# A change to a kernel

A Trainium2 kernel in raw Bass. Each change is traced through the code before it is run; then its result is given, and at the end why.

## The inputs

From the reference program:

~~~python
kernel_name = 'mk_conv_preact_d2_conv_nchw32_r4_d6d470'
~~~

The reference program's inputs, by name, type and shape:

~~~text
x: float32 [8, 32, 64, 64]
L0_conv_W_ih_f: float32 [64, 32]
L0_conv_W_hh_f: float32 [64, 16]
L0_conv_b_ih_f: float32 [64]
L0_conv_b_hh_f: float32 [64]
L0_conv_W_ih_b: float32 [64, 32]
L0_conv_W_hh_b: float32 [64, 16]
L0_conv_b_ih_b: float32 [64]
L0_conv_b_hh_b: float32 [64]
L0_conv_W_lin: float32 [32, 32]
L0_conv_b_lin: float32 [32]
L1_conv_conv_w: float32 [32, 32, 3, 3]
L1_conv_conv_b: float32 [32]
L1_conv_offx_dw_w: float32 [32, 1, 3, 3]
L1_conv_offx_dw_b: float32 [32]
L1_conv_offx_bn_g: float32 [32]
L1_conv_offx_bn_b: float32 [32]
L1_conv_offx_pw_w: float32 [9, 32, 1, 1]
L1_conv_offx_pw_b: float32 [9]
L1_conv_offy_dw_w: float32 [32, 1, 3, 3]
L1_conv_offy_dw_b: float32 [32]
L1_conv_offy_bn_g: float32 [32]
L1_conv_offy_bn_b: float32 [32]
L1_conv_offy_pw_w: float32 [9, 32, 1, 1]
L1_conv_offy_pw_b: float32 [9]
L1_conv_dscx_w: float32 [32, 32, 9]
L1_conv_dscy_w: float32 [32, 32, 9]
L1_conv_fus_w: float32 [32, 96, 1, 1]
L1_conv_fus_bn_g: float32 [32]
L1_conv_fus_bn_b: float32 [32]
~~~

## The kernel

This version passes the check below. Parts that the changes do not touch are left out, as marked.

~~~python
import concourse.bass as bass
from concourse import mybir
from contextlib import ExitStack
F32 = mybir.dt.float32
BF16 = mybir.dt.bfloat16
P = 128
Q = 4
C = 32
S = 64
PIX = S * S
L = 2 * PIX
HID = 16
K = 9
SEQ = 2 * S
DQ = Q * HID
GROUP = 4
NG = S // GROUP
ROWS = 8
CH = ROWS * S
NCH = L // CH
PAD = S + 2
PARTS = 3
ONE_ROW = 3 * C + PARTS * K
NROW = ONE_ROW + 2
HROWS = ROWS // 2
SL = HROWS * S
NSEL = Q * 4 + 2
GN_EPS = 1e-5
BN_EPS = 1e-5
GN1, GN2, BN, BNF = range(4)
(V_BLIN, V_CONVB, V_FG, V_FB, V_G1, V_G2) = range(6)
V_DWB, V_BNG, V_BNB, V_PWB = 6, 8, 10, 12
NVEC = 14
def build(nc, x, wx, whh, wlin, gate_bias, gate_ind, cw, fus, dsc, dwd, pw, dm, vec, avg, sel, pos, out):
    ACT = mybir.ActivationFunctionType
    ALU = mybir.AluOpType
    AX = mybir.AxisListType
    ds = bass.ds
    ctx = ExitStack()
    with ctx:
        def sb(name, shape, dt=F32):
            return ctx.enter_context(nc.sbuf_tensor(name, shape, dt))
        def sem(name):
            return ctx.enter_context(nc.semaphore(name))
# ... lines 45 to 49 left out
        wc = sb("wc", [P, 2, K * C])
# ... lines 51 to 53 left out
        pws = sb("pws", [P, 2, C])
        y8 = sb("y8", [P, 2, HROWS, Q, C])
        stats = sb("stats", [P, NCH, 6])
        small = sb("small", [P, 41])
# ... lines 58 to 61 left out
        psum = ctx.enter_context(nc.psum_tensor("psum", [P, 8 * CH], F32))
        ps = [psum[:, i * CH:(i + 1) * CH] for i in range(8)]
        xv = xs[:, :].rearrange("p (b f t) -> p b f t", b=2, f=S)
        xg = img[:, 0:L].rearrange("p (b f t) -> p b f t", b=2, f=S)
# ... lines 66 to 69 left out
        o = 0
        def region(n):
            nonlocal o
            o += n
            return wide[:, o - n:o]
        wx_s = region(2 * 4 * DQ).rearrange("p (d g m) -> p d g m", d=2, g=4)
        whh_s = region(4 * P).rearrange("p (g m) -> p g m", g=4)
        wlin_s = region(P)
        gb_f = region(2 * P)[0:12, :].rearrange("p (a m) -> p a m", a=2)
        gb_r = region(P)[0:12, :]
        gb_1 = region(P // 2)[0:12, :].bitcast(BF16)
        gb_2 = region(P // 2)[0:12, :].bitcast(BF16)
        gb_f32 = region(P // 2)
        gb_b = gb_f32.bitcast(BF16)
        gi_f32 = region(2 * GROUP * S)
        gi_b = gi_f32.bitcast(BF16)
        cells = region(2 * 5 * S).rearrange("p (b g n) -> p b g n", b=2, g=5)
        prod = region(2 * 2 * S).rearrange("p (b n) -> p b n", b=2)
        tc_ = region(2 * S).rearrange("p (b n) -> p b n", b=2)
        hst = region(2 * GROUP * SEQ).rearrange("p (s n) -> p s n", s=2 * GROUP)
        xst = region(2 * 2 * GROUP * SEQ).rearrange("p (s d f n) -> p s d f n", s=2, d=2, f=GROUP)
        dsc_s = region(2 * K * P)[0:C, :].rearrange("p (a k m) -> p a k m", a=2, k=K)
        f23_s = region(3 * C)[0:C, :].rearrange("p (a m) -> p a m", a=3)
        assert o <= 2 * L
        h_x = wide[:, 0:L]
        h_y = wide[:, L:2 * L]
        hxv = h_x.rearrange("p (b h w) -> p b h w", b=2, h=S)
        hyv = h_y.rearrange("p (b h w) -> p b h w", b=2, h=S)
        hv = (hxv, hyv)
        o = 0
        wm8 = region(2 * 2 * Q * C).rearrange("p (a e q n) -> p a e q n", a=2, e=2, q=Q)
        wcv = wc[:, :, :].rearrange("p a (k o) -> p a k o", k=K)
        xc = region(2 * SL).rearrange("p (a n) -> p a n", a=2)
        vt = region(2 * 4 * Q * SL).rearrange("p (a k q n) -> p a k q n", a=2, k=4, q=Q)
        v8 = region(2 * 2 * SL).rearrange("p (a q n) -> p a q n", a=2, q=2)
        yt = region(2 * Q * HROWS * P).rearrange("p (a q r m) -> p a q r m", a=2, q=Q, r=HROWS)
        oc = region(SL).bitcast(BF16).rearrange("p (a n) -> p a n", a=2)
        assert o <= 2 * L
        fin = h_y
        of = offs[:, :].bitcast(F32)
        stats_y = of[:, 0:2 * NCH * 6].rearrange("p (n s) -> p n s", s=6)
        cw_s = of[:, 0:K * P].rearrange("p (k m) -> p k m", k=K)
        cwf = of[:, K * P:2 * K * P].rearrange("p (k m) -> p k m", k=K)
        fus_s = of[:, 2 * K * P:2 * K * P + P]
        dmask = seq[0:ONE_ROW + 1, L:L + ONE_ROW + 1].bitcast(BF16).rearrange("p (a n) -> p a n", a=2)
        dwd_s = of[:, L // 2:L // 2 + 2 * K * C].rearrange("p (a k m) -> p a k m", a=2, k=K)
        stats_hy = of[:, L // 2 + 2 * K * C:L // 2 + 2 * K * C + NCH * 6].rearrange("p (n s) -> p n s", s=6)
        ob = [offs[:, a * L:(a + 1) * L] for a in range(2)]
        x_in = [sem(f"x_in{n}") for n in range(4)]; lstm_in = sem("lstm_in"); conv_in = sem("conv_in"); misc_in = sem("misc_in")
        pos_in = sem("pos_in"); dmask_in = sem("dmask_in"); act_turn = sem("act_turn"); stored = sem("stored"); stored_pool = sem("stored_pool")
        mean_in = sem("mean_in"); mean_out = sem("mean_out"); dev_in = sem("dev_in")
        var_out = sem("var_out"); sqrt_in = sem("sqrt_in"); sqrt_out = sem("sqrt_out")
        norm_done = sem("norm_done"); link = sem("link")
        xg_ready = sem("xg_ready"); gb_ready = sem("gb_ready"); gb_zero = sem("gb_zero"); halved = sem("halved")
        gates_ready = [sem(f"gates_ready{b}") for b in range(2)]
        sig_ready = [sem(f"sig_ready{b}") for b in range(2)]
        prod_ready = [sem(f"prod_ready{b}") for b in range(2)]
        c_ready = [sem(f"c_ready{b}") for b in range(2)]
        tc_ready = [sem(f"tc_ready{b}") for b in range(2)]
        h_ready = [sem(f"h_ready{b}") for b in range(2)]
        xst_ready = sem("xst_ready"); x_used = sem("x_used")
        hf_stored = sem("hf_stored"); h_stored = sem("h_stored"); h_last = sem("h_last")
        pool_turn = sem("pool_turn"); pe_turn = sem("pe_turn")
        lin_ready = sem("lin_ready"); x1_ready = sem("x1_ready")
        fuse_mm = sem("fuse_mm"); zeroed = sem("zeroed"); fuse_ev = sem("fuse_ev"); pool_chain = sem("pool_chain")
        pad_zero = sem("pad_zero"); pad_ready = [sem(f"pad_ready{b}") for b in range(2)]
        conv_mm = sem("conv_mm"); conv_ev = sem("conv_ev"); hx_mm = sem("hx_mm"); hx_ev = sem("hx_ev")
        hy_mm = sem("hy_mm"); hy_ev = sem("hy_ev")
        relu_x = sem("relu_x"); relu_y = sem("relu_y")
        off_mm, part1, rest1, part2, rest2, part3 = ([sem(f"{n}{a}") for a in "xy"]
                                                     for n in ("off_mm", "part1", "rest1", "part2", "rest2", "part3"))
        wm_ready = sem("wm_ready")
        xc_ready = sem("xc_ready"); oc_ready = sem("oc_ready"); d_ready = sem("d_ready"); d_read = sem("d_read"); v_ready = sem("v_ready")
        y_ready = sem("y_ready"); y_read_a = sem("y_read_a"); y_read_v = sem("y_read_v"); y8_ready = sem("y8_ready")
        out_ready = sem("out_ready"); out_read = sem("out_read"); fin_relu = sem("fin_relu"); fin_ready = sem("fin_ready")
        def pad_rows(b, row, dy, dx, n):
            return pad[:, b, ds(row + dy, n), dx:dx + S]
        def stream_gates(b, j):
            c0 = (4 * (j // GROUP) + 2 * b) * CH
            return psum[:, c0:c0 + 2 * CH].rearrange("p (g f t) -> p g f t", g=4, f=GROUP)[:, :, j % GROUP]
        UNROLL = 2 * GROUP
        ACT_UNROLL = 2 * UNROLL
        HATS = 9
        def hat_tile(par, i):
            return v8[:, par, :, :] if i == 8 else vt[:, par, i // 2, 2 * (i % 2):2 * (i % 2) + 2, :]
        USES, Y8_USE = 10, 4
        USE_BANK = (0, 1, 2, 0, 1, 2, 0, 1, 2, 1)
        USE_FREE = (-3, 0, -1, 1, 2, 3, 4, 5, 6, 8)
        def hat_use(i):
            return i if i < Y8_USE else i + 1
        Y_BANK, O_BANK = (3, 4, 5, 6), 7
        NORM_BANK = 7
        KINDS = 3
        ROUNDS = 4
        RC = NCH // ROUNDS
        block = ctx.enter_context(nc.Block())
        def load_x(queue, n, qs):
            b, rows = n // 2, slice((n % 2) * S // 2, (n % 2 + 1) * S // 2)
            for q in qs:
                queue.dma_start(xv[C * q:C * q + C, b, rows], x[2 * q + b, :, rows, :]).then_inc(x_in[n], 16)
        def store_out(queue, c, qs, landed):
            b, h0 = c // 4, 16 * (c % 4)
            for q in qs:
                queue.dma_start(out[2 * q + b, :, h0:h0 + 16, :],
                                fin.rearrange("p (b h w) -> p b h w", b=2, h=S)[C * q:C * q + C, b, h0:h0 + 16]
                                ).then_inc(landed, 16)
        @block.sync
        def _(sp):
# ... lines 178 to 186 left out
            for a in range(2):
                sp.dma_start(ob[a][ONE_ROW + 1:ONE_ROW + 2, :], pos.bitcast(BF16)).then_inc(pos_in, 16)
            for c in range(8):
                sp.wait_ge(fin_ready, c + 1)
                store_out(sp, c, (0, 1), stored)
            sp.wait_ge(stored, 16 * 8 * 2)
        @block.gpsimd
        def _(pool):
            chain = [0]
            def step(ins):
                chain[0] += 1
                ins.then_inc(pool_chain, 1)
                pool.wait_ge(pool_chain, chain[0])
            nc.gpsimd.memset(gi_f32, 0.0)
            nc.gpsimd.memset(gb_f32, 0.0).then_inc(gb_zero, 1)
            nc.gpsimd.memset(cells, 0.0)
            nc.gpsimd.memset(hst, 0.0).then_inc(zeroed, 1)
            nc.gpsimd.nop().then_inc(h_stored, 2)
            def stage_x(rows, rows_b, par):
                nc.gpsimd.tensor_copy(xst[:, par, 0].rearrange("p f (b t) -> p f b t", b=2),
                                      xg[:, :, rows, :].rearrange("p b f t -> p f b t"))
                nc.gpsimd.tensor_copy(xst[:, par, 1, ::-1].rearrange("p f (b t) -> p f b t", b=2),
                                      xg[:, :, rows_b, :].rearrange("p b f t -> p f b t")).then_inc(xst_ready, 1)
            def store_h(rows, rows_b, par, count, stores, staged):
                for b in range(2):
                    pool.wait_ge(h_ready[b], count)
                pool.wait_ge(xst_ready, staged)
                pool.sem_inc(pool_turn, 1)
                tile = hst[:, par * GROUP:(par + 1) * GROUP]
                nc.gpsimd.tensor_copy(hall[0:DQ, rows].rearrange("p f b t -> p f (b t)"), tile[0:DQ]).then_inc(hf_stored, 1)
                pool.wait_ge(hf_stored, stores)
                pool.sem_inc(pool_turn, 1)
                nc.gpsimd.tensor_copy(hall[DQ:P, rows_b].rearrange("p f b t -> p f (b t)"), tile[DQ:P, ::-1]
                                      ).then_inc(h_stored, 1)
            def halve(w, by):
                return nc.gpsimd.tensor_scalar(w, w, by, 1.0, ALU.mult, ALU.mult)
            pool.wait_ge(lstm_in, 16 * 5)
            pool.sem_inc(pool_turn, 1)
            halve(wx_s[:, :, 1:4, :], 0.5)
            halve(whh_s[:, 0, :], 0.5)
            halve(whh_s[:, 1:4, :], 0.25)
            halve(wlin_s, 0.5).then_inc(halved, 1)
            pool.wait_ge(xst_ready, 1)
            stage_x(ds(GROUP, GROUP), ds(S - 2 * GROUP, GROUP), 1)
            with pool.Fori(0, NG // 2 - 1) as it:
                for par in range(2):
                    pool.wait_ge(x_used, it * 2 + (par + 1))
                    pool.wait_ge(h_stored, it * 2 + (par + 2))
                    pool.sem_inc(pool_turn, 1)
                    stage_x(ds(it * (2 * GROUP) + (par + 2) * GROUP, GROUP),
                            ds(it * (-2 * GROUP) + (S - (par + 3) * GROUP), GROUP), par)
                    store_h(ds(it * (2 * GROUP) + par * GROUP, GROUP),
                            ds(it * (-2 * GROUP) + (S - (par + 1) * GROUP), GROUP), par,
                            it * (2 * GROUP) + ((par + 1) * GROUP + 1), it * 2 + (par + 1), it * 2 + (par + 3))
            store_h(ds(S - 2 * GROUP, GROUP), ds(GROUP, GROUP), 0, S - GROUP + 1, NG - 1, NG)
            pool.wait_ge(h_stored, 2 + NG - 1)
            pool.wait_ge(x_used, NG)
            nc.gpsimd.memset(pad[:, :, 0:PAD:PAD - 1, :], 0.0).then_inc(pad_zero, 1)
            nc.gpsimd.memset(pad[:, :, 1:1 + S, 0:PAD:PAD - 1], 0.0).then_inc(pad_zero, 1)
            for a in range(2):
                pool.wait_ge(off_mm[a], 2 * ROUNDS)
            step(nc.gpsimd.memset(wm8, 0.0))
            for a in range(2):
                for q in range(Q):
                    s_ = slice(C * q, C * q + C)
                    last = nc.gpsimd.tensor_copy(wm8[s_, a, q % 2, q, :], wcv[s_, a, 8, :])
            last.then_inc(wm_ready, 1)
            pool.wait_ge(wm_ready, 1)
            def chunk(a, b, r, g, fresh):
                for par in range(2):
                    if not fresh:
                        pool.wait_ge(d_ready, r * (2 * HATS) + (2 * HATS * g + HATS * par - HATS))
                    r4 = ds(r * ROWS + (1 + HROWS * par), HROWS)
                    src = pad[:, b, r4, 1:1 + S] if a == 0 else pad[:, b, 1:1 + S, r4].rearrange("p h w -> p w h")
                    nc.gpsimd.tensor_copy(oc[0:NROW, par, :], offs[0:NROW, ds(r * CH + (a * L + b * PIX + par * SL), SL)]
                                          ).then_inc(oc_ready, 1)
                    nc.gpsimd.tensor_copy(xc[:, par, :].rearrange("p (r n) -> p r n", r=HROWS), src).then_inc(xc_ready, 1)
            pool.wait_ge(pos_in, 32)
            for a in range(2):
                pool.wait_ge(part3[a], 2 * ROUNDS)
            for a in range(2):
                for b in range(2):
                    g0 = a * NCH + b * 8
                    if g0 == 0:
                        chunk(a, b, 0, 0, True)
                    if g0 == NCH:
                        pool.wait_ge(y8_ready, 2 * NCH)
                        step(nc.gpsimd.tensor_copy(wc[:, 0, :], wc[:, 1, :]))
                        step(nc.gpsimd.tensor_copy(wm8[:, 0], wm8[:, 1]))
                    with pool.Fori(1 if g0 == 0 else 0, 8) as r:
                        chunk(a, b, r, g0, False)
            for c in range(8):
                pool.wait_ge(fin_ready, c + 1)
                store_out(pool, c, (2, 3), stored_pool)
            pool.wait_ge(stored_pool, 16 * 8 * 2)
        @block.scalar
        def _(act):
            for n in range(4):
                load_x(act, n, (2, 3))
            act.dma_start(vecs[:, :], vec).then_inc(misc_in, 16)
            act.dma_start(avgs[:, :, :], avg).then_inc(misc_in, 16)
            act.dma_start(gb_f, gate_bias).then_inc(lstm_in, 16)
            act.wait_ge(gb_zero, 1)
            act.dma_start(gi_b[0:12, :], gate_ind.bitcast(BF16)).then_inc(lstm_in, 16)
            def norm_sqrt(i, n):
                act.wait_ge(sqrt_in, i + 1)
                nc.scalar.activation(nt[:, 3, 0:n], nt[:, 2, 0:n], ACT.Sqrt).then_inc(sqrt_out, 1)
# ... lines 294 to 304 left out
            def gate_functions(b, j, count):
                act.wait_ge(gates_ready[b], count)
                nc.scalar.activation(cells[:, b, 0:4, :], stream_gates(b, j), ACT.Tanh).then_inc(sig_ready[b], 1)
            def cell_tanh(b, count):
                act.wait_ge(c_ready[b], count)
                nc.scalar.activation(tc_[:, b], cells[:, b, 4, :], ACT.Tanh, scale=0.5).then_inc(tc_ready[b], 1)
            def act_step(j, count):
                for b in range(2):
                    gate_functions(b, j, count)
                    cell_tanh(b, count)
# ... lines 315 to 317 left out
            for a in range(2):
                act.wait_ge(fuse_mm, a + 1)
                nc.scalar.activation(wc[:, a, :], ps[a][:, 0:K * C], ACT.Copy, scale=-1.0).then_inc(fuse_ev, 1)
            act.wait_ge(fuse_mm, 3)
            for n in range(3):
                m = min(4, K - 4 * n) * P
                last = nc.scalar.activation(of[:, K * P + 4 * P * n:K * P + 4 * P * n + m], ps[(2, 3, 6)[n]][:, 0:m], ACT.Copy)
            nc.scalar.activation(cbias, ps[6][:, P:P + 1], ACT.Copy).then_inc(fuse_ev, 1)
            norm_sqrt(GN2, 2)
            act.wait_ge(norm_done, GN2 + 1)
# ... lines 328 to 330 left out
            with act.Fori(0, NCH // 2) as it:
                for par in range(2):
                    act.wait_ge(conv_mm, it * 2 + (par + 1))
                    nc.scalar.activation(acc[:, ds(it * (2 * CH) + par * CH, CH)], ps[par][:, :], ACT.Identity,
                                         bias=cbias[:, 0:1]).then_inc(conv_ev, 1)
                    act.wait_ge(hy_mm, it * 2 + (par + 1))
                    nc.scalar.activation(h_y[:, ds(it * (2 * CH) + par * CH, CH)], ps[4 + par][:, :], ACT.Identity,
                                         bias=vecs[:, V_DWB + 1:V_DWB + 2]).then_inc(hy_ev, 1)
            norm_sqrt(BN, 2)
            def relu_image(b):
                v = h_y[:, b * PIX:(b + 1) * PIX]
                nc.scalar.activation(v, v, ACT.Relu, bias=coef[:, BN, 1, 1:2], scale=coef[:, BN, 0, 1:2]
                                     ).then_inc(relu_y, 1)
            def parts_x(rd):
                for ready, done in ((off_mm[0], part1[0]), (rest1[0], part2[0]), (rest2[0], part3[0])):
                    for n in range(2):
                        act.wait_ge(ready, 2 * rd + n + 1)
                        nc.scalar.activation(ob[0][0:ONE_ROW + 1, (RC * rd + 2 * n) * CH:(RC * rd + 2 * n + 2) * CH],
                                             psum[0:ONE_ROW + 1, 2 * n * CH:(2 * n + 2) * CH], ACT.Identity,
                                             bias=vecs[0:ONE_ROW + 1, V_PWB:V_PWB + 1]).then_inc(done, 1)
            act.wait_ge(norm_done, BN + 1)
            relu_image(0)
            parts_x(0)
            relu_image(1)
            for rd in range(1, ROUNDS):
                parts_x(rd)
            with act.Fori(0, 2 * NCH) as g:
                for par in range(2):
                    act.wait_ge(y_ready, g * (2 * Q) + (par * Q + 1))
                    nc.scalar.activation(yt[:, par, 0, :, :], ps[Y_BANK[0]].rearrange("p (r m) -> p r m", r=HROWS),
                                         ACT.Copy).then_inc(y_read_a, 1)
                    for u in range(USES):
                        if u == Y8_USE:
                            act.wait_ge(y8_ready, g * 2 + (par + 1))
                            nc.scalar.activation(y8[:, par, :, :, :],
                                                 ps[USE_BANK[u]].rearrange("p (r q m) -> p r q m", r=HROWS, q=Q),
                                                 ACT.Copy).then_inc(d_read, 1)
                        else:
                            i = u if u < Y8_USE else u - 1
                            act.wait_ge(d_ready, g * (2 * HATS) + (par * HATS + i + 1))
                            nc.scalar.activation(hat_tile(par, i), ps[USE_BANK[u]].rearrange("p (q n) -> p q n", q=2),
                                                 ACT.Abs).then_inc(d_read, 1)
            norm_sqrt(BNF, 1)
            act.wait_ge(norm_done, BNF + 1)
            for c in range(8):
                v = ds(c * (L // 8), L // 8)
                nc.scalar.activation(fin[:, v], acc[:, v], ACT.Relu, bias=coef[:, BNF, 1, 0:1],
                                     scale=coef[:, BNF, 0, 0:1]).then_inc(fin_relu, 1)
        @block.vector
        def _(dve):
            chain = [0]
            def step(ins):
                chain[0] += 1
                ins.then_inc(link, 1)
                dve.wait_ge(link, chain[0])
            def norm(i, n, eps, gamma, beta):
                v = nc.vector
                m, var = mv[:, 0:n, 0], mv[:, 0:n, 1]
                t = [nt[:, j, 0:n] for j in range(8)]
                sc, sh = coef[:, i, 0, 0:n], coef[:, i, 1, 0:n]
                gm, gv = ps[NORM_BANK][:, 0:n], ps[NORM_BANK][:, 8:8 + n]
                v.tensor_copy(t[0], m).then_inc(mean_in, 1)
                dve.wait_ge(mean_out, i + 1)
                step(v.tensor_copy(t[6], gm))
                step(v.tensor_tensor(t[1], m, t[6], ALU.subtract))
                step(v.tensor_tensor(t[1], t[1], t[1], ALU.mult))
                v.tensor_tensor(t[1], t[1], var, ALU.add).then_inc(dev_in, 1)
                dve.wait_ge(var_out, i + 1)
                v.tensor_scalar(t[2], gv, float(eps), None, ALU.add).then_inc(sqrt_in, 1)
                dve.wait_ge(sqrt_out, i + 1)
                step(v.reciprocal(t[4], t[3]))
                step(v.tensor_tensor(t[5], t[4], t[4], ALU.mult))
                step(v.tensor_tensor(t[5], t[5], t[2], ALU.mult))
                step(v.tensor_scalar(t[5], t[5], -0.5, 1.5, ALU.mult, ALU.add))
                step(v.tensor_tensor(sc, t[4], t[5], ALU.mult))
                if gamma is not None:
                    step(v.tensor_tensor(sc, sc, gamma, ALU.mult))
                step(v.tensor_tensor(t[7], t[6], sc, ALU.mult))
                if beta is None:
                    ins = v.tensor_scalar(sh, t[7], -1.0, None, ALU.mult)
                else:
                    ins = v.tensor_tensor(sh, beta, t[7], ALU.subtract)
                ins.then_inc(norm_done, 1)
                dve.wait_ge(norm_done, i + 1)
            def stats_of(src, b, lo=0, hi=NCH // 2):
                for r in range(lo, hi):
                    n = b * (NCH // 2) + r
                    last = nc.vector.bn_stats(stats[:, n, :], src(b, r))
                return last
            def aggregate(n):
                for j in range(n):
                    k = NCH // n
                    last = nc.vector.bn_aggr(mv[:, j, :], stats[:, j * k:(j + 1) * k, :])
                step(last)
            flat = lambda t: (lambda b, r: t[:, b * PIX + r * CH:b * PIX + (r + 1) * CH])
            for n in range(4):
                dve.wait_ge(x_in[n], 16 * Q)
                last = stats_of(flat(xs), n // 2, (n % 2) * 4, (n % 2) * 4 + 4)
            step(last)
            aggregate(2)
            dve.wait_ge(misc_in, 32)
# ... lines 432 to 435 left out
            dve.wait_ge(gb_zero, 1)
            step(nc.vector.tensor_tensor(gb_r, gb_f[:, 0, :], gb_f[:, 1, :], ALU.add))
            step(nc.vector.tensor_copy(gb_1, gb_r))
            step(nc.vector.scalar_tensor_tensor(gb_r, gb_1, vecs[0:12, V_G1:V_G1 + 1], gb_r, ALU.mult, ALU.add))
            step(nc.vector.tensor_copy(gb_2, gb_r))
            nc.vector.scalar_tensor_tensor(gb_b[0:12, :], gb_2, vecs[0:12, V_G2:V_G2 + 1], gb_r,
                                           ALU.mult, ALU.add).then_inc(gb_ready, 1)
# ... lines 443 to 450 left out
            def cell(b, count):
                dve.wait_ge(sig_ready[b], count)
                nc.vector.scalar_tensor_tensor(prod[:, b].rearrange("p (g n) -> p g n", g=2), cells[:, b, 1:3, :], 1.0,
                                               cells[:, b, 0:5:4, :], ALU.add, ALU.mult).then_inc(prod_ready[b], 1)
                dve.wait_ge(prod_ready[b], count)
                nc.vector.scalar_tensor_tensor(cells[:, b, 4, :], prod[:, b, S:2 * S], 0.5, prod[:, b, 0:S],
                                               ALU.mult, ALU.add).then_inc(c_ready[b], 1)
            def hidden(b, j, count, group=None):
                if group is not None:
                    dve.wait_ge(h_stored, group)
                dve.wait_ge(tc_ready[b], count)
                nc.vector.scalar_tensor_tensor(hst[:, j, b * S:(b + 1) * S], cells[:, b, 3, :], 1.0, tc_[:, b],
                                               ALU.add, ALU.mult).then_inc(h_ready[b], 1)
            def dve_step(j, count, group):
                for b in range(2):
                    cell(b, count)
                    hidden(b, j, count, group if b == 0 and j % GROUP == 0 else None)
# ... lines 468 to 476 left out
            def stats_x1(c):
                dve.wait_ge(x1_ready, 4 + 4 * (c + 1))
                for b in range(2):
                    last = nc.vector.bn_stats(stats[:, b * (NCH // 2) + c, :], flat(xs)(b, c))
                return last
# ... lines 482 to 498 left out
            for n in range(NCH):
                v = h_x[:, n * CH:(n + 1) * CH]
                dve.wait_ge(hx_mm, n + 1)
                nc.vector.tensor_scalar(v, ps[2 + n % 2][:, :], vecs[:, V_DWB:V_DWB + 1], None, ALU.add).then_inc(hx_ev, 1)
                dve.wait_ge(hy_ev, n + 1)
                nc.vector.bn_stats(stats_hy[:, n, :], h_y[:, n * CH:(n + 1) * CH])
# ... lines 505 to 510 left out
            def relu_round(rd):
                v = h_x[:, rd * RC * CH:(rd + 1) * RC * CH]
                step(nc.vector.tensor_scalar(v, v, coef[:, BN, 0, 0:1], coef[:, BN, 1, 0:1], ALU.mult, ALU.add))
                nc.vector.tensor_scalar(v, v, 0.0, None, ALU.max).then_inc(relu_x, 1)
            def parts_y(rd):
                for ready, done in ((off_mm[1], part1[1]), (rest1[1], part2[1]), (rest2[1], part3[1])):
                    for n in range(2):
                        dve.wait_ge(ready, 2 * rd + n + 1)
                        nc.vector.tensor_scalar(ob[1][0:ONE_ROW + 1, (RC * rd + 2 * n) * CH:(RC * rd + 2 * n + 2) * CH],
                                                psum[0:ONE_ROW + 1, (RC + 2 * n) * CH:(RC + 2 * n + 2) * CH],
                                                vecs[0:ONE_ROW + 1, V_PWB + 1:V_PWB + 2], None, ALU.add).then_inc(done, 1)
# ... lines 522 to 527 left out
            def hats(r, g, par, between=None):
                for i in range(HATS):
                    if i in (0, 1, 3):
                        evac_y(r, g, par, (0, 1, 3).index(i) + 1)
                    v = hat_tile(par, i)
                    dve.wait_ge(d_read, r * (2 * USES) + (g * 2 * USES + par * USES + hat_use(i) + 1))
                    nc.vector.tensor_scalar(v, v, 1.0, 1.0, ALU.min, ALU.subtract).then_inc(v_ready, 1)
                    if i == 6 and between is not None:
                        gather(*between)
            def evac_y(r, g, par, q):
                dve.wait_ge(y_ready, r * (2 * Q) + (g * 2 * Q + par * Q + q + 1))
                nc.vector.tensor_copy(yt[:, par, q, :, :], ps[Y_BANK[q]].rearrange("p (r m) -> p r m", r=HROWS)
                                      ).then_inc(y_read_v, 1)
            def sums_of(a, b, r, par):
                r4 = ds(r * ROWS + HROWS * par, HROWS)
                return accv[:, b, r4, :] if a == 0 else accv[:, b, :, r4].rearrange("p h w -> p w h")
            def gather(a, b, r, par, count, before=None):
                dve.wait_ge(out_ready, count)
                if before is not None:
                    dve.wait_ge(out_read, count + 1)
                v = sums_of(a, b, r, par)
                nc.vector.tensor_tensor(v, ps[O_BANK][:, 0:SL].rearrange("p (r n) -> p r n", r=HROWS), v,
                                        ALU.add).then_inc(out_read, 1)
                if before is not None:
                    slot_stats(*before)
            def slot_stats(b, r, par):
                return nc.vector.bn_stats(stats_y[:, ds(r * 2 + (b * NCH + par), 1), :].rearrange("p o s -> p (o s)"),
                                          sums_of(1, b, r, par))
            dve.wait_ge(part3[0], 2 * ROUNDS)
            for a in range(2):
                for b in range(2):
                    g0 = a * NCH + b * 8
                    def chunk(r, rprev, ahead):
                        if ahead:
                            before = (a, b, rprev, 1, r * 2 + 2 * g0, (b, rprev, 0) if a == 1 else None)
                        elif g0:
                            last = (g0 // 8 - 1) % 2
                            before = ((g0 // 8 - 1) // 2, last, 7, 1, 2 * g0, (last, 7, 0) if g0 > NCH else None)
                        else:
                            before = None
                        hats(r, g0, 0, before)
                        hats(r, g0, 1, (a, b, r, 0, r * 2 + (2 * g0 + 1),
                                        None if a == 0 else (b, rprev, 1) if ahead else (0, 7, 1) if b == 1 else None))
# ... lines 571 to 583 left out
        def _(pe):
            mm = nc.tensor.matmul
            def norm_mm(i, n):
                m = avgs[:, 0 if i <= GN2 else 1, :]
                pe.wait_ge(mean_in, i + 1)
                mm(ps[NORM_BANK][:, 0:n], m, nt[:, 0, 0:n], start=True, stop=True).then_inc(mean_out, 1)
                pe.wait_ge(dev_in, i + 1)
                mm(ps[NORM_BANK][:, 8:8 + n], m, nt[:, 1, 0:n], start=True, stop=True).then_inc(var_out, 1)
            pe.wait_ge(misc_in, 32)
            norm_mm(GN1, 2)
# ... lines 594 to 606 left out
            def gates_h(b, j, count):
                pe.wait_ge(h_ready[b], count)
                pe.sem_inc(pe_turn, 1)
                gates = stream_gates(b, j)
                for g in range(4):
                    for d in range(2):
                        half = slice(DQ * d, DQ * d + DQ)
                        last = mm(gates[half, g], whh_s[:, g, half],
                                  hst[:, (j - 1) % UNROLL, b * S:(b + 1) * S], start=False, stop=True,
                                  skip_group_check=True)
                last.then_inc(gates_ready[b], 1)
# ... lines 618 to 623 left out
            def pe_step(j, count, group):
                for b in range(2):
                    gates_h(b, j, count)
                    if group is not None:
                        gates_x(b, j % GROUP, 1 - j // GROUP, group)
# ... lines 629 to 633 left out
            for st in range(UNROLL):
                pe_step(st, S - UNROLL + st + 1, NG if st < GROUP else None)
            def fuse(t):
                for a in range(2):
                    last = mm(ps[a][:, t * C:(t + 1) * C], dsc_s[:, a, t, :], f23_s[:, a, :], start=(t == 0), stop=(t == K - 1))
                    if t == K - 1:
                        last.then_inc(fuse_mm, 1)
                mm(ps[(2, 3, 6)[t // 4]][:, (t % 4) * P:(t % 4 + 1) * P], cw_s[:, t, :], fus_s, start=(t % 4 == 0),
                   stop=(t % 4 == 3))
            pe.wait_ge(conv_in, 16 * 7)
            pe.wait_ge(h_stored, 2 + NG - 1)
            pe.wait_ge(h_last, 1)
            for n in range(NCH):
                pe.wait_ge(x1_ready, 2 * n + 2)
                mm(ps[4 + n % 2], wlin_s, seq[:, n * 4 * SEQ:(n + 1) * 4 * SEQ], start=True, stop=True).then_inc(lin_ready, 1)
                if 1 <= n <= K:
                    fuse(n - 1)
            mm(ps[6][:, P:P + 1], fus_s, vecs[:, V_CONVB:V_CONVB + 1], start=False, stop=True).then_inc(fuse_mm, 1)
            norm_mm(GN2, 2)
            pe.wait_ge(fuse_ev, 3)
            for n in range(NCH):
# ... lines 655 to 661 left out
                for t in range(K):
                    for j in range(KINDS):
                        for q in range(Q):
                            rows, to = slice(C * q, C * q + C), (q + j) % Q
                            w = cwf[rows, t, rows] if j == 0 else dwd_s[rows, j - 1, t, :]
                            last = mm(ps[2 * j + n % 2][C * to:C * to + C, :], w,
                                      pad[rows, b, r0 + t // 3:r0 + t // 3 + ROWS, t % 3:t % 3 + S],
                                      start=(t == 0), stop=(t == K - 1))
# ... lines 670 to 674 left out
            for rd in range(ROUNDS):
# ... lines 676 to 678 left out
                for n in range(RC):
                    if rd > 0 and n % 2 == 0:
                        for a in range(2):
                            pe.wait_ge(part3[a], 2 * rd - 2 + n // 2 + 1)
                    r0 = slice((n0 + n) * ROWS, (n0 + n + 1) * ROWS)
                    for a in range(2):
                        for q in range(Q):
                            at = (q + a + 1) % Q
                            rows = slice(C * at, C * at + C)
                            rhs = hv[0][rows, b, r0, :] if a == 0 else hv[1][rows, b, :, r0].rearrange("p h w -> p w h")
                            last = mm(ps[RC * a + n][C * q:C * q + C, :], pws[rows, a, :], rhs, start=True, stop=True)
                        if n % 2 == 1:
                            last.then_inc(off_mm[a], 1)
                for m, (ready, done) in enumerate(((part1, rest1), (part2, rest2))):
                    for n in range(RC):
                        for a in range(2):
                            if n % 2 == 0:
                                pe.wait_ge(ready[a], 2 * rd + n // 2 + 1)
                            last = mm(ps[RC * a + n][0:ONE_ROW + 1, :], dmask[:, m, :],
                                      ob[a][0:ONE_ROW + 1, (RC * rd + n) * CH:(RC * rd + n + 1) * CH],
                                      start=False, stop=True, skip_group_check=True)
                            if n % 2 == 1:
                                last.then_inc(done[a], 1)
            COLUMN_TILES = [slice(C * j, C * j + C) for j in range(4)]
            def free_bank(s, slots, u):
                if not (isinstance(s, int) and (s + slots) * USES + USE_FREE[u] <= 0):
                    pe.wait_ge(d_read, s * USES + (slots * USES + USE_FREE[u]))
            def dist(s, slots, par, i):
                free_bank(s, slots, hat_use(i))
                bank = ps[USE_BANK[hat_use(i)]]
                for e in range(2):
                    k = 4 * Q + e if i == 8 else 4 * (2 * (i % 2) + e) + i // 2
                    for c in COLUMN_TILES:
                        last = mm(bank[c, e * SL:(e + 1) * SL], sels[:, k, c], oc[0:NROW, par, :],
                                  start=(e == 0), stop=(e == 1))
                last.then_inc(d_ready, 1)
            def project(s, slots, par):
                if not (isinstance(s, int) and s + slots < 1):
                    pe.wait_ge(y_read_a, s + slots)
                    pe.wait_ge(y_read_v, s * (Q - 1) + slots * (Q - 1))
                for r in range(HROWS):
                    for e in range(2):
                        for q in range(Q):
                            c = slice(C * q, C * q + C)
                            last = mm(ps[Y_BANK[q]][S * e:S * e + S, r * P:(r + 1) * P], xc[c, par, r * S:(r + 1) * S],
                                      wcv[c, 0, e:8:2, :], start=(r == 0), stop=(r == HROWS - 1))
                            if e == 1 and r == HROWS - 1:
                                last.then_inc(y_ready, 1)
            def project_last(s, slots, par):
                free_bank(s, slots, Y8_USE)
                for r in range(HROWS):
                    x_r = xc[:, par, r * S:(r + 1) * S]
                    for j, c in enumerate(COLUMN_TILES):
                        half = slice((j % 2) * C, (j % 2) * C + C)
                        last = mm(ps[USE_BANK[Y8_USE]][c, r * P:(r + 1) * P], x_r[:, half], wm8[:, 0, j // 2],
                                  start=(r == 0), stop=(r == HROWS - 1))
                last.then_inc(y8_ready, 1)
            GROUPS = HROWS * 5
            GROUPS_AFTER = (0, 3, 3, 2, 1, 3, 3, 3, 2, 0)
            def product(s, slots, par, group):
                k, r = group // HROWS, group % HROWS
                if group == 0:
                    pe.wait_ge(y_read_a, s + (slots + 1))
                    pe.wait_ge(y_read_v, s * (Q - 1) + (slots + 1) * (Q - 1))
                    pe.wait_ge(out_read, s + (slots + 2))
                if r == 0:
                    pe.wait_ge(v_ready, s * HATS + (slots * HATS + min(2 * k + 2, HATS)))
                    if k == 4:
                        pe.wait_ge(d_read, s * USES + (slots * USES + Y8_USE + 1))
                cols = slice(r * S, (r + 1) * S)
                for q in range(Q):
                    w, v = ((y8[:, par, r, q, :], v8[:, par, q // 2, cols]) if k == 4 else
                            (yt[:, par, q, r, k * C:(k + 1) * C], vt[:, par, k, q, cols]))
                    last = mm(ps[O_BANK][C * q:C * q + C, cols], w, v, start=(group == 0), stop=(group == GROUPS - 1))
                if group == GROUPS - 1:
                    last.then_inc(out_ready, 1)
            def slot(s, slots, par, ahead):
                nslots = 0 if slots is None else slots + 1
                if ahead:
                    pe.wait_ge(xc_ready, s + (nslots + 1))
                    pe.wait_ge(oc_ready, s + (nslots + 1))
                    project(s, nslots, 1 - par)
                for u in range(USES):
                    if ahead and u == Y8_USE:
                        project_last(s, nslots, 1 - par)
                    elif ahead:
                        dist(s, nslots, 1 - par, u if u < Y8_USE else u - 1)
                    if slots is not None:
                        g0 = sum(GROUPS_AFTER[:u])
                        for group in range(g0, g0 + GROUPS_AFTER[u]):
                            product(s, slots, par, group)
            pe.wait_ge(pos_in, 32)
            for a in range(2):
                pe.wait_ge(part3[a], 2 * ROUNDS)
            pe.wait_ge(wm_ready, 1)
            slot(0, None, 1, True)
            with pe.Fori(0, 2 * NCH - 1) as g:
                for par in range(2):
                    slot(g * 2, par, par, True)
            slot(4 * NCH - 2, 0, 0, True)
            slot(4 * NCH - 2, 1, 1, False)
            norm_mm(BNF, 1)
def layout(inputs):
    import numpy as np
    f = np.float32
    g = {k: np.asarray(v) for k, v in inputs.items()}
    order = (2, 0, 1, 3)
    wx = np.zeros((P, 2, 4, DQ), f)
    whh = np.zeros((P, 4, P), f)
    wlin = np.zeros((P, P), f)
    gb = np.zeros((12, 2, P), f)
    for q in range(Q):
        for d, n in enumerate("fb"):
            hid = slice(q * HID, (q + 1) * HID)
            col = slice(d * DQ + q * HID, d * DQ + (q + 1) * HID)
            wih, wh = g[f"L0_conv_W_ih_{n}"], g[f"L0_conv_W_hh_{n}"]
            for j, t in enumerate(order):
                wx[q * 32:(q + 1) * 32, d, j, hid] = wih[t * HID:(t + 1) * HID].T
                whh[col, j, col] = wh[t * HID:(t + 1) * HID].T
# ... lines 798 to 802 left out
    for p in range(PARTS):
        for j in range(4):
            gi[4 * p + j, j * GROUP * S:(j + 1) * GROUP * S] = 1 if j == 0 else 0.5
    cw = np.zeros((P, K, P), f)
    fus = np.zeros((P, P), f)
    fw = g["L1_conv_fus_w"][:, :, 0, 0]
    for q in range(Q):
        s = slice(q * 32, (q + 1) * 32)
        for t in range(9):
            cw[s, t, s] = g["L1_conv_conv_w"][:, :, t // 3, t % 3]
# ... lines 813 to 819 left out
    vec = np.zeros((P, NVEC), f)
    for a, n in enumerate("xy"):
        w = g[f"L1_conv_dsc{n}_w"]
        pww, pwb = g[f"L1_conv_off{n}_pw_w"][:, :, 0, 0], g[f"L1_conv_off{n}_pw_b"]
        for q in range(Q):
            s = slice(q * 32, (q + 1) * 32)
            for k in range(K):
                dsc[:, a, k, s] = w[:, :, k]
# ... lines 828 to 837 left out
    for q in range(Q):
        s = slice(q * 32, (q + 1) * 32)
        vec[s, V_BLIN] = g["L0_conv_b_lin"]
        vec[s, V_CONVB] = g["L1_conv_conv_b"]
# ... lines 842 to 850 left out
    for n in range(NSEL):
        for e in range(2):
            q, k = (n // 4, 2 * (n % 4) + e) if n < 4 * Q else (2 * (n - 4 * Q) + e, 8)
            for p in range(PARTS):
                sel[C * q + p * K + k, n, e * S:(e + 1) * S] = 1
# ... lines 856 to 862 left out
    pos = np.tile(np.arange(S), L // S)[None].astype(f)
# ... lines 864 to 866 left out
def kernel(**inputs):
# ... lines 868 to 873 left out
    for name, a in layout(inputs).items():
        a = _np.ascontiguousarray(a)
        arrays[f"in_{name}_dram"] = a
        args[name] = nc.dram_tensor(f"in_{name}_dram", a.shape, _mybir.dt.from_np(a.dtype), kind="ExternalInput").ap()
    args["fus"] = (args["fus"], args.pop("f23"))
    out = nc.dram_tensor("out_0_dram", (2 * Q, C, S, S), _mybir.dt.float32, kind="ExternalOutput").ap()
# ... lines 880 to 883 left out
~~~

## The check

Each version is built for the chip and then run in the instruction-level simulator with its race detector on. The run must end, and the outputs must be finite and agree with the reference within bounds. A version can fail by a data race, a semaphore race, a deadlock, NaN or inf, wrong values, a read of memory that it has not written, or a refusal by the build. The simulator fills memory that was never written with NaN and refuses most reads of bytes that still belong to an earlier tile.

## Change 1, to the kernel above

~~~diff
--- before.py
+++ after.py
@@ -97,7 +97,6 @@
         hyv = h_y.rearrange("p (b h w) -> p b h w", b=2, h=S)
         hv = (hxv, hyv)
         o = 0
-        wm8 = region(2 * 2 * Q * C).rearrange("p (a e q n) -> p a e q n", a=2, e=2, q=Q)
         wcv = wc[:, :, :].rearrange("p a (k o) -> p a k o", k=K)
         xc = region(2 * SL).rearrange("p (a n) -> p a n", a=2)
         vt = region(2 * 4 * Q * SL).rearrange("p (a k q n) -> p a k q n", a=2, k=4, q=Q)
@@ -138,7 +137,7 @@
         relu_x = sem("relu_x"); relu_y = sem("relu_y")
         off_mm, part1, rest1, part2, rest2, part3 = ([sem(f"{n}{a}") for a in "xy"]
                                                      for n in ("off_mm", "part1", "rest1", "part2", "rest2", "part3"))
-        wm_ready = sem("wm_ready")
+        y8_zero = sem("y8_zero"); y8_half = sem("y8_half")
         xc_ready = sem("xc_ready"); oc_ready = sem("oc_ready"); d_ready = sem("d_ready"); d_read = sem("d_read"); v_ready = sem("v_ready")
         y_ready = sem("y_ready"); y_read_a = sem("y_read_a"); y_read_v = sem("y_read_v"); y8_ready = sem("y8_ready")
         out_ready = sem("out_ready"); out_read = sem("out_read"); fin_relu = sem("fin_relu"); fin_ready = sem("fin_ready")
@@ -152,7 +151,7 @@
         HATS = 9
         def hat_tile(par, i):
             return v8[:, par, :, :] if i == 8 else vt[:, par, i // 2, 2 * (i % 2):2 * (i % 2) + 2, :]
-        USES, Y8_USE = 10, 4
+        USES, Y8_USE = 10, 0
         USE_BANK = (0, 1, 2, 0, 1, 2, 0, 1, 2, 1)
         USE_FREE = (-3, 0, -1, 1, 2, 3, 4, 5, 6, 8)
         def hat_use(i):
@@ -199,6 +198,7 @@
                 pool.wait_ge(pool_chain, chain[0])
             nc.gpsimd.memset(gi_f32, 0.0)
             nc.gpsimd.memset(gb_f32, 0.0).then_inc(gb_zero, 1)
+            nc.gpsimd.memset(y8[:, :, :, :, :], 0.0).then_inc(y8_zero, 1)
             nc.gpsimd.memset(cells, 0.0)
             nc.gpsimd.memset(hst, 0.0).then_inc(zeroed, 1)
             nc.gpsimd.nop().then_inc(h_stored, 2)
@@ -245,13 +245,6 @@
             nc.gpsimd.memset(pad[:, :, 1:1 + S, 0:PAD:PAD - 1], 0.0).then_inc(pad_zero, 1)
             for a in range(2):
                 pool.wait_ge(off_mm[a], 2 * ROUNDS)
-            step(nc.gpsimd.memset(wm8, 0.0))
-            for a in range(2):
-                for q in range(Q):
-                    s_ = slice(C * q, C * q + C)
-                    last = nc.gpsimd.tensor_copy(wm8[s_, a, q % 2, q, :], wcv[s_, a, 8, :])
-            last.then_inc(wm_ready, 1)
-            pool.wait_ge(wm_ready, 1)
             def chunk(a, b, r, g, fresh):
                 for par in range(2):
                     if not fresh:
@@ -272,7 +265,6 @@
                     if g0 == NCH:
                         pool.wait_ge(y8_ready, 2 * NCH)
                         step(nc.gpsimd.tensor_copy(wc[:, 0, :], wc[:, 1, :]))
-                        step(nc.gpsimd.tensor_copy(wm8[:, 0], wm8[:, 1]))
                     with pool.Fori(1 if g0 == 0 else 0, 8) as r:
                         chunk(a, b, r, g0, False)
             for c in range(8):
@@ -354,22 +346,24 @@
             relu_image(1)
             for rd in range(1, ROUNDS):
                 parts_x(rd)
+            act.wait_ge(y8_zero, 1)
             with act.Fori(0, 2 * NCH) as g:
                 for par in range(2):
-                    act.wait_ge(y_ready, g * (2 * Q) + (par * Q + 1))
-                    nc.scalar.activation(yt[:, par, 0, :, :], ps[Y_BANK[0]].rearrange("p (r m) -> p r m", r=HROWS),
-                                         ACT.Copy).then_inc(y_read_a, 1)
-                    for u in range(USES):
-                        if u == Y8_USE:
-                            act.wait_ge(y8_ready, g * 2 + (par + 1))
-                            nc.scalar.activation(y8[:, par, :, :, :],
-                                                 ps[USE_BANK[u]].rearrange("p (r q m) -> p r q m", r=HROWS, q=Q),
-                                                 ACT.Copy).then_inc(d_read, 1)
-                        else:
-                            i = u if u < Y8_USE else u - 1
-                            act.wait_ge(d_ready, g * (2 * HATS) + (par * HATS + i + 1))
-                            nc.scalar.activation(hat_tile(par, i), ps[USE_BANK[u]].rearrange("p (q n) -> p q n", q=2),
-                                                 ACT.Abs).then_inc(d_read, 1)
+                    act.wait_ge(y8_ready, g * 2 + (par + 1))
+                    for e in range(2):
+                        half = slice(S * e, S * e + S)
+                        last = nc.scalar.activation(y8[half, par, :, e:Q:2, :],
+                                                    ps[USE_BANK[Y8_USE]][half, 0:2 * HROWS * C].rearrange(
+                                                        "p (r q m) -> p r q m", r=HROWS, q=2), ACT.Copy)
+                    last.then_inc(d_read, 1)
+                    for i in range(HATS):
+                        act.wait_ge(d_ready, g * (2 * HATS) + (par * HATS + i + 1))
+                        nc.scalar.activation(hat_tile(par, i), ps[USE_BANK[hat_use(i)]].rearrange("p (q n) -> p q n", q=2),
+                                             ACT.Abs).then_inc(d_read, 1)
+                        if i == 0:
+                            act.wait_ge(y_ready, g * (2 * Q) + (par * Q + 1))
+                            nc.scalar.activation(yt[:, par, 0, :, :], ps[Y_BANK[0]].rearrange("p (r m) -> p r m", r=HROWS),
+                                                 ACT.Copy).then_inc(y_read_a, 1)
             norm_sqrt(BNF, 1)
             act.wait_ge(norm_done, BNF + 1)
             for c in range(8):
@@ -716,7 +710,19 @@
                 if not (isinstance(s, int) and s + slots < 1):
                     pe.wait_ge(y_read_a, s + slots)
                     pe.wait_ge(y_read_v, s * (Q - 1) + slots * (Q - 1))
+                free_bank(s, slots, Y8_USE)
                 for r in range(HROWS):
+                    pair = (0, 1) if r < 2 else (2, 3)
+                    if r == 2:
+                        pe.wait_ge(y8_half, s + (slots + 1))
+                    for r8 in (r * 2 % HROWS, r * 2 % HROWS + 1):
+                        for q in pair:
+                            c, e = slice(C * q, C * q + C), q % 2
+                            at = (2 * r8 + q // 2) * C
+                            last = mm(ps[USE_BANK[Y8_USE]][S * e:S * e + S, at:at + C], xc[c, par, r8 * S:(r8 + 1) * S],
+                                      wcv[c, 0, 8, :], start=(r8 == 0 and q < 2), stop=True, skip_group_check=True)
+                        if r8 == HROWS - 1:
+                            last.then_inc(y8_half if r < 2 else y8_ready, 1)
                     for e in range(2):
                         for q in range(Q):
                             c = slice(C * q, C * q + C)
@@ -724,17 +730,8 @@
                                       wcv[c, 0, e:8:2, :], start=(r == 0), stop=(r == HROWS - 1))
                             if e == 1 and r == HROWS - 1:
                                 last.then_inc(y_ready, 1)
-            def project_last(s, slots, par):
-                free_bank(s, slots, Y8_USE)
-                for r in range(HROWS):
-                    x_r = xc[:, par, r * S:(r + 1) * S]
-                    for j, c in enumerate(COLUMN_TILES):
-                        half = slice((j % 2) * C, (j % 2) * C + C)
-                        last = mm(ps[USE_BANK[Y8_USE]][c, r * P:(r + 1) * P], x_r[:, half], wm8[:, 0, j // 2],
-                                  start=(r == 0), stop=(r == HROWS - 1))
-                last.then_inc(y8_ready, 1)
             GROUPS = HROWS * 5
-            GROUPS_AFTER = (0, 3, 3, 2, 1, 3, 3, 3, 2, 0)
+            GROUPS_AFTER = (0, 2, 2, 3, 2, 3, 2, 3, 3, 0)
             def product(s, slots, par, group):
                 k, r = group // HROWS, group % HROWS
                 if group == 0:
@@ -759,10 +756,8 @@
                     pe.wait_ge(oc_ready, s + (nslots + 1))
                     project(s, nslots, 1 - par)
                 for u in range(USES):
-                    if ahead and u == Y8_USE:
-                        project_last(s, nslots, 1 - par)
-                    elif ahead:
-                        dist(s, nslots, 1 - par, u if u < Y8_USE else u - 1)
+                    if ahead and u != Y8_USE:
+                        dist(s, nslots, 1 - par, u - 1)
                     if slots is not None:
                         g0 = sum(GROUPS_AFTER[:u])
                         for group in range(g0, g0 + GROUPS_AFTER[u]):
@@ -770,7 +765,6 @@
             pe.wait_ge(pos_in, 32)
             for a in range(2):
                 pe.wait_ge(part3[a], 2 * ROUNDS)
-            pe.wait_ge(wm_ready, 1)
             slot(0, None, 1, True)
             with pe.Fori(0, 2 * NCH - 1) as g:
                 for par in range(2):
~~~

### Trace

1. Hunks in order.
 - `wm8` leaves `wide`, so `xc`, `vt`, `v8`, `yt` and `oc` move down 512 columns.
 - `wm_ready` is replaced by `y8_zero` and `y8_half`.
 - `Y8_USE` goes from 4 to 0, which renumbers `hat_use` and the bank uses.
 - Pool zeroes `y8` at the start. Its build of `wm8` and the `wm8` switch at `g0 == NCH` go.
 - ACT evacuates `y8` in two 64-partition halves first, and `yt` after hat 0.
 - PE folds the eighth-tap projection into `project` (bank 0, `xc`, `wcv[c, 0, 8, :]`). `project_last` and PE's `wm_ready` wait go.
 - `GROUPS_AFTER` changes, and `dist` takes `u - 1`.

2. Layout. `xc` is 0:512, `vt` 512:8704, `v8` to 9728, `yt` to 13824, `oc` to 14080, below 2L = 16384. These lie over `h_x` and `h_y`. Does anything write them before the offset matmuls have read the images? Pool still waits `off_mm[a]` for 8 on both and `part3[a]` before its first `chunk`. ACT and DVE write `vt` and `yt` only after PE signals that follow those matmuls. Sound.

3. Bank uses with `Y8_USE = 0`: banks are 0,1,2,0,1,2,0,1,2,1. Use 0 needs the previous slot's use 6, count 7 - 10 = -3. Use 1 needs use 9: 0. Use 2 needs use 8: -1. Use 3 needs use 0: 1. Uses 4 to 8 give 2 to 6, and use 9 needs use 7: 8. All equal `USE_FREE`. ACT increments `d_read` once for y8 and then for hats 0 to 8, so hat i has count i + 2, which is DVE's `hat_use(i) + 1`. The product's k = 4 wait becomes count 1, the y8 read. The numbering holds.

4. Eighth projection. r = 0 takes r8 = 0,1; r = 1 takes 2,3; r = 2 takes 0,1; r = 3 takes 2,3. Quarters 0,1 go first, then 2,3. Output is 64 x 32 from `xc[c]` 32 x 64 and `wcv` 32 x 32. The column offset is (2*r8 + q//2)*32, at most 224, so 256 columns of the bank. `start` is true only at r8 = 0 for q = 0 (partitions 0:64) and q = 1 (64:128). These clear the bits of each half once, and every later column is written once onto a clear bit, so it overwrites. Values are right.

5. Could two row tiles meet in one bank and quadrant? q = 0 and q = 1 write different quadrants. q = 2 shares quadrants with q = 0. The Trainium skill's page on PSUM reports a collision for different row tiles of one bank and quadrant. `pe.wait_ge(y8_half, s + (slots + 1))` stands before the q = 2,3 pair. The first trip wants 1 and the increment at r = 1 has been issued; a trip for slot 31 wants 32 after 32 increments. No self-deadlock, and the pairs are separated.

6. ACT's copy: source `[half, 0:256]` as (r, 2, m), target `y8[half, par, :, e:Q:2, :]`, so element q//2 of half e lands on q = e + 2*(q//2). This matches the bank. The old `wm8` gave zeros where q % 2 differed from e; those zeros now come from Pool's memset of the dedicated `y8`. ACT waits `y8_zero`, and PE reads after `d_read`, so the zeros are ordered too. The memset covers a whole contiguous tensor. Only the second half copy increments; ACT is strict FIFO per the skill and the increment comes with the later instruction.

7. Reuse of `y8[:, par]`: slot n+2's `y8_ready` is issued after `slot(n)` has issued all products of slot n, and matmuls complete in program order per the TensorE page. The group sum is 0+2+2+3+2+3+2+3+3+0 = 20 = `GROUPS`. No product is lost.

8. Can the new order lock? `project` for slot n+1 needs `d_read` of 10(n+1) - 3, which are ACT reads of slot n, whose distances were all issued in the previous `slot` call. ACT's `yt` read after hat 0 needs `y_ready` of slot n, issued before those distances. DVE's `gather` of slot n-1 after hat 6 needs products issued before use 9. No cycle appears.

9. Waits attached to the moved increment: who uses `y8_ready`? ACT, and Pool at `g0 == NCH`: `pool.wait_ge(y8_ready, 2 * NCH)` then `step(nc.gpsimd.tensor_copy(wc[:, 0, :], wc[:, 1, :]))`. Direction 0 has 2 x 8 x 2 = 32 slots, numbered 0 to 31, and 2*NCH = 32, so the wait is met by slot 31's increment. Before the change `project_last` followed `project`, so that increment followed every read of `wc[:, 0]` in slot 31.

10. Now, for slot 31 at r = 3, PE issues r8 = 2,3 for q = 2,3, and the last does `then_inc(y8_half if r < 2 else y8_ready, 1)`. After it, in the same trip, come eight matmuls, e = 0,1 and q = 0..3, reading `wcv[c, 0, e:8:2, :]`. `wcv` is a view of `wc`, so these read taps 0 to 7 of `wc[:, 0, :]`, which Pool's copy overwrites. Does another wait cover them?

11. Pool's preceding waits: the last chunk of b = 1 (g = 8, r = 7, par = 1) waits `d_ready` for 7*18 + 144 + 9 - 9 = 270, the distances of slots 0 to 29. It then stages slot 31's `oc` and `xc`, and waits `y8_ready` for 32. `y_ready`, which the last four of those eight matmuls raise, is never awaited by Pool, nor is `d_ready` for slot 31 before the copy. PE waits for nothing from Pool between the y8 increment and the eight reads. Read and write are unordered on every schedule, and the tail matmuls are issued right behind the increment that releases Pool.

12. Weighing. Bank numbering, zero halves, bits and deadlock hold. Left-out lines of the preparation do not touch this point. The certain fault is Pool's switch of `wc[:, 0, :]` at the change of direction, released by an increment that now precedes the last reads of the old weights. Wrong values could follow on some timing, but the race detector should meet the unordered pair first. Forecast: a data race on `wc` between PE and Pool.

Verdict before the run: it fails with a data race (chance of passing: 5 in 100).

### Result

The version failed with a data race.

~~~text
RaceCondition: Single-core race (core 0)
WRITE(wc) without proper synchronization with prior op READ(wc) which is PE instruction #9539, but this WRITE is only synchronized with PE instructions through #9538.
Prior Instruction I-5213 :  PE Matmult out=[dt.float32@psum_set+1920:[[4096, 64], [1, 128]]] in=[dt.float32@wc_set:[[576, 32], [64, 4], [1, 32]], dt.float32@wide_set+448:[[16384, 32], [1, 64]]] start_tensor_calc=False stop_tensor_calc=True tile_size=(32, 64) tile_position=(0, 0) 
Current Instruction I-356 :  PL TensorCopy wait:S[y8_ready]>=32 out=[dt.float32@wc_set:[[576, 128], [1, 288]]] in=[dt.float32@wc_set+288:[[576, 128], [1, 288]]]  update:S[pool_chain]++1
~~~

## Trying a fix

Step 10 found this fault: PE Matmult I-5213, instruction #9539, reads taps 0 to 7 of `wc` just after the `y8_ready` increment on #9538, while Pool's copy I-356 waits only for `y8_ready` >= 32. Pool must instead await slot 31's last read, `y_ready` >= 4 * 32 = 128.

~~~diff
--- before.py
+++ after.py
@@ -264,5 +264,5 @@
                         chunk(a, b, 0, 0, True)
                     if g0 == NCH:
-                        pool.wait_ge(y8_ready, 2 * NCH)
+                        pool.wait_ge(y_ready, 2 * NCH * Q)
                         step(nc.gpsimd.tensor_copy(wc[:, 0, :], wc[:, 1, :]))
                     with pool.Fori(1 if g0 == 0 else 0, 8) as r:
~~~

Count 128 of `y_ready` comes from the q = 3, e = 1 matmul at r = 3 of slot 31, the last instruction of that `project`, so all reads of direction 0's weights precede the copy. Slot 32 waits for `xc_ready`, which Pool raises after the copy, so no increment runs ahead. PE reaches 128 without Pool's next chunk, so no deadlock appears. The remaining risk is a fault in direction 1, which the stopped run never reached. Chance of passing: 92 in 100.

The patched version passed the check.

The run confirms that the wait for 128 on `y_ready` closes the race and that direction 1, which the stopped run never reached, passes; it was not run on a chip. The patch cures the fault and gives up no part of the change: the copy now waits for exactly the last read. The try names `y_ready` >= 128 as what Pool must await, but a count raised by slot 31's last read or by a later PE matmul that does not itself wait for the copy would order the copy too, such as `d_ready` >= 31 * 9 + 1 = 280. The try also says that I-5213 reads taps 0 to 7. It is the e = 0 matmul and reads `wcv[c, 0, 0:8:2, :]`, taps 0, 2, 4 and 6; the eight matmuls after the increment read taps 0 to 7 together.

## Why change 1 failed

The rule that decides the case is in the message: a semaphore wait covers an engine's work only up to the instruction that carries the counted increment. Before the change `project_last` ran after `project`, so its increment followed all reads of `wc[:, 0, :]` in the slot, and Pool's wait was enough.

A chip is exposed too: the overview page says unsynchronised engines touching the same memory are a real hazard, and slot 31 could use the other direction's weights (not run).

The trace in hindsight. The forecast was right. Steps 9 to 11 decided it, and their numbers recount: 7*18 + 144 + 9 - 9 = 270 is 30 slots of nine, and 2 * NCH is 32. The patched version differs from the failing one only in Pool's wait, so its pass settles for the check the doubts on bank numbering, the zeroed halves of `y8`, the `y8_half` separation and deadlock in steps 3 to 8. It does not settle the row-tile question for a chip. Step 12's remark about the left-out preparation lines was a guess, though the deciding lines are all printed.

To carry over. When an instruction that carries a semaphore increment is moved earlier in its engine's sequence, list every waiter on that semaphore. For each waiter, check that every conflicting access that used to come no later than the increment, and now comes after it, is ordered by some other wait.
